# A change to a kernel

A Trainium2 kernel in Tile for eight cores. Each change is traced through the code before it is run; then its result is given, and at the end why.

## The inputs

From the reference program:

~~~python
kernel_name = 'mk_rec_standalone_d1_rec_9f20fc'
def setup_float32(seed: int = 0):
    np.random.seed(seed)
    _w = jnp.asarray
    def _rec_inputs():
        import jax
        import jax.numpy as jnp
        _rk = jax.random.key(0)
        r_sparse_embedding = -9.29491e-06 + 0.100016 * jax.random.normal(jax.random.fold_in(_rk, 1), (1024, 39, 64), jnp.float32)
        return r_sparse_embedding
    r_sparse_embedding = _rec_inputs()
    def _L0_rec_setup():
        import jax, jax.numpy as jnp
        import numpy as np
        B, F, E = (2048, 39, 64)
        HID = [64, 64, 64]
        def _cin_layer(Xk, X0, W, b):
            O = W.shape[0]
            Hk, Fdim = (Xk.shape[1], X0.shape[1])
            Wr = W.reshape(O, Hk, Fdim)
            return jnp.einsum('bhe,bfe,ohf->boe', Xk, X0, Wr) + b[None, :, None]
        key = jax.random.key(0)
        ks = jax.random.split(key, 10)
        x = jax.random.normal(ks[0], (B, F, E), dtype=jnp.float32) * 0.1
        in0, in12 = (F * F, F * HID[0])
        W0 = jax.random.normal(ks[1], (HID[0], in0), dtype=jnp.float32) * 0.02
        b0 = jnp.zeros((HID[0],), dtype=jnp.float32)
        W1 = jax.random.normal(ks[2], (HID[1], in12), dtype=jnp.float32) * 0.02
        b1 = jnp.zeros((HID[1],), dtype=jnp.float32)
        W2 = jax.random.normal(ks[3], (HID[2], in12), dtype=jnp.float32) * 0.02
        b2 = jnp.zeros((HID[2],), dtype=jnp.float32)
        fc_w = jax.random.normal(ks[4], (1, sum(HID)), dtype=jnp.float32) * 0.05
        fc_b = jnp.zeros((1,), dtype=jnp.float32)
        return {'sparse_embedding': x, 'W0': W0, 'b0': b0, 'W1': W1, 'b1': b1, 'W2': W2, 'b2': b2, 'fc_w': fc_w, 'fc_b': fc_b}
    _L0_rec_all = _L0_rec_setup()
    _L0_rec_in = {k: v for k, v in _L0_rec_all.items() if k in ('W0', 'b0', 'W1', 'b1', 'W2', 'b2', 'fc_w', 'fc_b', )}
    del _L0_rec_all
    return {
        "r_sparse_embedding": r_sparse_embedding,
        "L0_rec_W0": _L0_rec_in["W0"],
        "L0_rec_b0": _L0_rec_in["b0"],
        "L0_rec_W1": _L0_rec_in["W1"],
        "L0_rec_b1": _L0_rec_in["b1"],
        "L0_rec_W2": _L0_rec_in["W2"],
        "L0_rec_b2": _L0_rec_in["b2"],
        "L0_rec_fc_w": _L0_rec_in["fc_w"],
        "L0_rec_fc_b": _L0_rec_in["fc_b"],
    }
def setup_inputs():
    return {k: jnp.asarray(v).astype(jnp.bfloat16) for k, v in setup_float32(0).items()}
~~~

## The kernel

This version passes the check below.

~~~python
import concourse.bass as bass
from concourse import mybir
from concourse.masks import make_identity
BF = mybir.dt.bfloat16
F32 = mybir.dt.float32
MUL = mybir.AluOpType.mult
ADD = mybir.AluOpType.add
AF = mybir.ActivationFunctionType
AX = mybir.AxisListType
F, E, H = 39, 64, 64
NB = 128
N = NB * E
CH = [1024, 1024, 2048, 2048, 2048]
C0 = [sum(CH[:i]) for i in range(len(CH))]
SUB = [(c, o, min(1024, w)) for c, w in enumerate(CH) for o in range(0, w, 1024)]
NS = len(SUB)
SH = [(0, 0, 0), (22, 28, 34), (7, 16, 25), (3, 18, 33)]
PAIRS = [(0, 1), (1, 2), (0, 2), (0, 3), (1, 3), (2, 3)]
ONES = float.fromhex("0x1.007f00p+0")
R3 = 3 * F
XR = 78
def pack_runs(i, k):
    pos = []
    for j in range(3):
        d, a = (SH[k][j] - SH[i][j]) % F, SH[i][j]
        if d > 19:
            d, a = F - d, SH[k][j]
        pos.append((d, a))
    (d0, a0), (d1, a1), (d2, a2) = pos
    if d1 - d0 == d2 - d1 and a1 - a0 == a2 - a1:
        return [(0, 3, d0, a0, d1 - d0, a1 - a0)]
    if (d1 - d0) * 77 + a1 - a0 >= 0:
        return [(0, 2, d0, a0, d1 - d0, a1 - a0), (2, 1, d2, a2, 0, 0)]
    return [(0, 1, d0, a0, 0, 0), (1, 2, d1, a1, d2 - d1, a2 - a1)]
def input_shard_spec():
    return {"r_sparse_embedding": (("core_a", "core_b", "hbm"), None, None)}
def kernel(tc, ins, outs):
    nc = tc.nc
    x = ins["r_sparse_embedding"]
    W0, W1, W2 = ins["L0_rec_W0"], ins["L0_rec_W1"], ins["L0_rec_W2"]
    b0, b1, b2 = ins["L0_rec_b0"], ins["L0_rec_b1"], ins["L0_rec_b2"]
    fcw_d, fcb_d = ins["L0_rec_fc_w"], ins["L0_rec_fc_b"]
    out = outs[0]
    xv = x.rearrange("b f e -> f b e")
    xds = [nc.dram_tensor(f"xd{c}", [XR, w], BF) for c, w in enumerate(CH)]
    def xrows(c, dims, first):
        w = CH[c]
        return bass.AP(tensor=xds[c][:].tensor, offset=first * w, ap=[[s * w, n] for s, n in dims] + [[1, w]])
    with (
        tc.sbuf_pool(name="const", bufs=1) as cp,
        tc.sbuf_pool(name="res", bufs=1) as rp,
        tc.sbuf_pool(name="work", bufs=3) as wp,
        tc.sbuf_pool(name="prods", bufs=4) as qp_,
        tc.psum_pool(name="ps", bufs=7) as pp,
        tc.psum_pool(name="pf", bufs=1) as pf,
        tc.manual_schedule(),
    ):
        V, G, A, SP = nc.vector, nc.gpsimd, nc.scalar, nc.sync
        T = [rp.tile([128, 4, w], BF, name=f"T{c}") for c, w in enumerate(CH)]
        Y = rp.tile([115, N // 2], BF, name="Y")
        PQ = cp.tile([NB, 12, E], BF, name="PQ")
        pd = nc.dram_tensor("pd", [12, N], BF)
        def ones(eng, ap):
            eng.memset(ap.bitcast(F32), ONES)
        def xcols(c):
            return xv[:, C0[c] // E : (C0[c] + CH[c]) // E, :]
        def x_xd(c):
            for r in (0, F):
                SP.dma_start(out=xds[c][r : r + F, :].rearrange("f (b e) -> f b e", e=E), in_=xcols(c))
        def x_T(c):
            SP.dma_start(out=T[c][0:F, 0, :].rearrange("f (b e) -> f b e", e=E), in_=xcols(c))
        def T_xd(c, lo=0, hi=2048):
            src = T[c][0:F, 0, lo:hi]
            w, n = CH[c], hi - lo
            SP.dma_start(
                out=bass.AP(tensor=xds[c][:].tensor, offset=lo, ap=[[w, F], [F * w, 2], [1, n]]),
                in_=bass.AP(tensor=src.tensor, offset=src.offset, ap=[[src.ap[0][0], F], [0, 2], [1, n]]),
            )
        def xd_T(c, i, lo, hi):
            w = CH[c]
            def src(dims, first):
                return bass.AP(
                    tensor=xds[c][:].tensor, offset=first * w + lo, ap=[[k * w, n] for k, n in dims] + [[1, hi - lo]]
                )
            if i == 4:
                SP.dma_start(out=T[c][R3:128, 0:3, lo:hi], in_=src([(1, 11), (13, 3)], 0))
            elif i == 0 and c > 1:
                SP.dma_start(out=T[c][F:R3, 0, lo:hi], in_=src([(0, 2), (1, F)], 0))
            else:
                q = SH[i]
                SP.dma_start(out=T[c][0:R3, i, lo:hi], in_=src([(q[1] - q[0], 3), (1, F)], q[0]))
        def x_PQ(h):
            b = slice(64 * h, 64 * h + 64)
            SP.dma_start(
                out=PQ[b, 0:6, :].rearrange("b (i k) e -> b i (k e)", k=2),
                in_=bass.AP(
                    tensor=x[:, :, :].tensor, offset=(64 * h * F + 11) * E, ap=[[F * E, 64], [13 * E, 3], [1, 2 * E]]
                ),
            )
        def prod_pq(h):
            s = slice(64 * h, 64 * h + 64)
            for lo, hi, b in ((0, 4, 2), (4, 6, 0)):
                G.tensor_tensor(PQ[s, 6 + lo : 6 + hi, :], PQ[s, lo:hi, :], PQ[s, b : b + hi - lo, :], MUL)
        def PQ_pd(k, n=1):
            SP.dma_start(
                out=pd[:, 2048 * k : 2048 * (k + n)].rearrange("r (b e) -> b r e", e=E), in_=PQ[32 * k : 32 * (k + n)]
            )
        def pd_Y(k, n=1, eng=SP):
            for p in range(2):
                src = pd[:, 2048 * k : 2048 * (k + n)].rearrange("r (k p n) -> p r k n", p=2, n=1024)[p]
                r = 64 * p + F
                eng.dma_start(
                    out=Y[r : r + 12, 1024 * k : 1024 * (k + n)].rearrange("r (k n) -> r k n", n=1024), in_=src
                )
        w0f = cp.tile([H, F * F], BF, name="w0f")
        w2f = cp.tile([128, H * F // 2], BF, name="w2f")
        w1f = cp.tile([H, H * F], BF, name="w1f")
        fcw = cp.tile([128, 3], BF, name="fcw")
        bv = cp.tile([128, 3], BF, name="bv")
        fcb = cp.tile([1, 1], BF, name="fcb")
        warm_in = cp.tile([128, 512], BF, name="warm_in")
        V.memset(warm_in[:], 0.0)
        warm_ps = pp.tile([128, 512], F32, name="warm_ps", tag="a")
        def spin(n, cols=512):
            for _ in range(n):
                nc.tensor.matmul(warm_ps[:, 0:cols], lhsT=warm_in[:, 0:128], rhs=warm_in[:, 0:cols], start=True, stop=True)
        spin(9)
        x_xd(0)
        SP.dma_start(out=w0f[:], in_=W0[:, :])
        SP.dma_start(
            out=w2f[:], in_=bass.AP(tensor=W2[:, :].tensor, offset=0, ap=[[H * F // 2, 2], [H * F, H], [1, H * F // 2]])
        )
        SP.dma_start(out=w1f[:], in_=W1[:, :])
        for h in range(2):
            G.dma_start(
                out=fcw[H * h : H * h + H, :], in_=fcw_d[:, :].rearrange("a (l o) -> o (a l)", o=H),
                allow_slow_non_contiguous=True,
            )
        G.dma_start(out=bv[:, 0:1], in_=bass.AP(tensor=b0[:].tensor, offset=0, ap=[[0, 2], [1, H], [1, 1]]))
        G.dma_start(out=bv[0:H, 1:2], in_=b1[:].unsqueeze(1))
        G.dma_start(out=bv[0:H, 2:3], in_=b2[:].unsqueeze(1))
        G.dma_start(out=fcb[:], in_=fcb_d[:].unsqueeze(1))
        warm = cp.tile([1, 2], F32, name="warm")
        V.memset(warm[:], 1.0)
        A.activation(warm[0:1, 0:1], warm[0:1, 1:2], AF.Square)
        ident = cp.tile([128, 128], BF, name="ident")
        PWq = cp.tile([H, 7, 128], BF, name="PWq")
        PWr = cp.tile([H, 7, 128], BF, name="PWr")
        Z = cp.tile([128, 95], BF, name="Z")
        V.memset(Z[:], 0.0)
        V.memset(PWq[:, 3:7, :], 0.0)
        V.memset(PWr[:, 6, :], 0.0)
        ones(V, T[0][96:128, 3, :])
        sel = cp.tile([128, 2], BF, name="sel")
        V.memset(sel[:], 0.0)
        V.memset(sel[0:64, 0:1], 1.0)
        V.memset(sel[64:128, 1:2], 1.0)
        self_ = cp.tile([128, 2], F32, name="self_")
        V.tensor_copy(self_[:], sel[:])
        VV = cp.tile([H, R3], BF, name="VV")
        V.memset(VV[:], 0.0)
        make_identity(nc, ident[:])
        ones(V, T[1][96:128, 3, :])
        rest = [T[c][96:128, 3, o : o + 1024] for c in range(2, len(CH)) for o in range(0, CH[c], 1024)]
        for a in rest[:3]:
            ones(G, a)
        xd_T(0, 0, 0, 1024)
        xd_T(0, 4, 0, 1024)
        xd_T(0, 1, 0, 1024)
        xd_T(0, 2, 0, 1024)
        x_xd(1)
        x_T(2)
        xd_T(0, 3, 0, 1024)
        x_PQ(0)
        xd_T(1, 0, 0, 1024)
        xd_T(1, 4, 0, 1024)
        T_xd(2, 0, 1024)
        xd_T(1, 1, 0, 1024)
        xd_T(1, 2, 0, 1024)
        T_xd(2, 1024, 2048)
        xd_T(1, 3, 0, 1024)
        xd_T(2, 0, 0, 1024)
        xd_T(2, 4, 0, 1024)
        xd_T(2, 1, 0, 1024)
        xd_T(2, 2, 0, 1024)
        w1t = cp.tile([H, F, H], BF, name="w1t")
        w1v = w1f[:].rearrange("h (k f) -> h f k", f=F)
        G.tensor_copy(w1t[:, 24:39, :], w1v[:, 24:39, :])
        def make_D(S, D, cpy):
            st, pitch, o0 = S[:].tensor, S[:].ap[0][0], S[:].offset
            V.tensor_tensor(
                D[:, :, 0:39],
                bass.AP(tensor=st, offset=o0 + 1, ap=[[pitch, H], [1, 19], [60, 39]]),
                bass.AP(tensor=st, offset=o0 + 59, ap=[[pitch, H], [59, 19], [60, 39]]),
                ADD,
            )
            cpy(D[:, :, 39:77], D[:, :, 0:38])
        def pack(S, D, PW, lin, engs):
            st, pitch, o0 = S[:].tensor, S[:].ap[0][0], S[:].offset
            dt, dp, d0 = D[:].tensor, D[:].ap[0][0], D[:].offset
            cps = []
            for t, (i, k) in enumerate(PAIRS):
                for j, n, d, a, sd, sa in pack_runs(i, k):
                    cps.append(
                        (
                            PW[:, t, F * j : F * (j + n)].rearrange("h (j f) -> h j f", f=F),
                            bass.AP(
                                tensor=dt, offset=d0 + (d - 1) * 77 + a, ap=[[dp, H], [sd * 77 + sa, n], [1, F]]
                            ),
                        )
                    )
            c13 = d0 + 12 * 77
            cps.append((PW[:, 0:3, R3:128], bass.AP(tensor=dt, offset=c13, ap=[[dp, H], [13, 3], [1, 11]])))
            wt, wp_, w6 = PW[:].tensor, PW[:].ap[0][0], PW[:].offset + 6 * 128
            def twice(col, step, dims, src, first, sdims):
                return (
                    bass.AP(tensor=wt, offset=w6 + col, ap=[[wp_, H], [step, 2]] + dims),
                    bass.AP(tensor=src.tensor, offset=src.offset + first, ap=[src.ap[0], [0, 2]] + sdims),
                )
            cps.append(twice(45, 64, [[2, 3], [1, 2]], D[:], 12 * 77 + 11, [[13, 3], [1, 2]]))
            cps.append(twice(0, 64, [[1, F]], S[:], 0, [[60, F]]))
            if lin:
                ln = o0 + 58
                cps.append((PW[:, 3:6, R3:128], bass.AP(tensor=st, offset=ln, ap=[[pitch, H], [13 * 59, 3], [59, 11]])))
                cps.append(twice(39, 64, [[2, 3], [1, 2]], S[:], 58 + 11 * 59, [[13 * 59, 3], [59, 2]]))
            for n, (o, i) in enumerate(cps):
                e = engs[n % len(engs)]
                (e.copy if e is A else e.tensor_copy)(o, i)
        def transpose_w(PW, L, name, cpy):
            ps = pw[name]
            for t in range(7):
                nc.tensor.transpose(ps[:, t, :], PW[:, t, :], ident[0:H, 0:H])
            cpy(L[:], ps[:])
        pw = {}
        Lq = cp.tile([128, 7, H], BF, name="Lq")
        Lr = cp.tile([128, 7, H], BF, name="Lr")
        Dq = cp.tile([H, 19, 77], BF, name="Dq")
        Dr = cp.tile([H, 19, 77], BF, name="Dr")
        Sq = cp.tile([H, 58, 59], BF, name="Sq")
        Sr = cp.tile([H, 58, 59], BF, name="Sr")
        w0v = w0f[:].rearrange("o (f g) -> o f g", g=F)
        V.tensor_copy(Z[0:H, 31:32], fcw[0:H, 2:3])
        V.tensor_copy(Z[H:128, 63:64], fcw[H:128, 2:3])
        Vx = cp.tile([H, 59], BF, name="Vx")
        V.tensor_copy(Vx[:, 58:59], fcw[0:H, 1:2])
        bias = cp.tile([128, 2], F32, name="bias")
        V.tensor_copy(bias[:, 1:2], fcw[:, 0:1])
        A.copy(Sq[:, 0:39, 39:58], w0v[:, :, 0:19])
        V.tensor_copy(Sq[:, 0:39, 0:39], w0v)
        V.tensor_copy(bias[:, 0:1], bv[:, 0:1])
        V.tensor_copy(Sq[:, 39:58, 0:39], Sq[:, 0:19, 0:39])
        make_D(Sq, Dq, V.tensor_copy)
        pack(Sq, Dq, PWq, False, [V])
        vp = pp.tile([H, F], F32, name="vp", tag="a")
        for h in range(H // 2):
            nc.tensor.matmul(
                vp[:], lhsT=Z[:, 31 - h : 95 - h], rhs=w2f[:, F * h : F * h + F], start=h == 0, stop=h == H // 2 - 1
            )
        A.copy(Vx[:, 0:39], vp[:])
        A.copy(Vx[:, 39:58], vp[:, 0:19])
        A.copy(w1t[:, 8:24, :], w1v[:, 8:24, :])
        P, ps, sb = {}, {}, {}
        fy = pf.tile([128, 64 + NB], F32, name="fy")
        fin, yp = fy[:, 0:64], fy[0:1, 64 : 64 + NB]
        cvec = cp.tile([R3, 1], BF, name="cvec")
        kst = cp.tile([1, 1], F32, name="kst")
        khl = cp.tile([1, 2, 128], BF, name="khl")
        one64 = cp.tile([1, 64], BF, name="one64")
        V.memset(khl[:], 0.0)
        V.memset(one64[:], 1.0)
        nc.tensor.matmul(fin, lhsT=warm_in[:, 0:128], rhs=warm_in[:, 0:64], start=True, stop=False)
        def order(s):
            return (0, 1, 2, 3, 4, 5) if s in (1, 2, 3, 5) else (1, 2, 0, 3, 4, 5)
        def vec(s, ts=None):
            ts = ts or order(s)
            c, o, w = SUB[s]
            if s not in P:
                P[s] = qp_.tile([128, 6, 1024], BF, name="P")
            for n in ts:
                i, k = PAIRS[n]
                e = G if n == {0: 0, 1: 5, 6: 5}.get(s) else V
                cuts = [(e, 0, w)]
                if s in (2, 3, 4, 5) and n == 5:
                    cuts = [(G, 0, w // 2), (V, w // 2, w)]
                for e, a, z in cuts:
                    e.tensor_tensor(P[s][:, n, a:z], T[c][:, i, o + a : o + z], T[c][:, k, o + a : o + z], MUL)
        def squares(s):
            c, o, w = SUB[s]
            r = 64 * (s % 2)
            A.activation(Y[r : r + F, s // 2 * 1024 : s // 2 * 1024 + w], T[c][0:F, 0, o : o + w], AF.Square)
        started = set()
        def bank(nm, s):
            if (nm, s) not in ps:
                ps[nm, s] = pp.tile([128, 512], F32, name="m" + nm, tag="a")
            return ps[nm, s]
        def mm(s, nm, ts=None, last=False):
            c, o, w = SUB[s]
            hw = w // 2
            L = Lq if nm == "q" else Lr
            p = bank(nm, s)
            for n in ts or order(s):
                st = (nm, s) not in started
                started.add((nm, s))
                for hf in range(2):
                    nc.tensor.matmul(
                        p[64 * hf : 64 * hf + 64, 0:hw], lhsT=L[:, n, :], rhs=P[s][:, n, hf * hw : hf * hw + hw],
                        start=st, stop=last and n == 5,
                    )
        def mm2(s, last=False):
            for n in order(s):
                mm(s, "q", [n], last)
                mm(s, "r", [n], last)
        def half_passes(k, rparts=None):
            for nm, L in (("q", Lq), ("r", Lr)):
                for s in (2 * k, 2 * k + 1):
                    hw, st = 512, ("q", s) not in started if nm == "q" else ("r", s) not in started
                    started.add((nm, s))
                    rows = slice(64 * (s % 2), 64 * (s % 2) + 51)
                    parts = rparts if rparts and s % 2 and nm == "r" else [(bank(nm, s), 0, hw)]
                    for p, a, n in parts:
                        for hf in range(2):
                            y = 1024 * k + hf * hw + a
                            nc.tensor.matmul(
                                p[64 * hf : 64 * hf + 64, 0:n], lhsT=L[rows, 6, :], rhs=Y[rows, y : y + n],
                                start=st, stop=not st,
                            )
        def linear(s):
            c, o, w = SUB[s]
            for k in range(w // 128):
                b = (C0[c] + o) // 128 + k
                a = o + 128 * k
                nc.tensor.matmul(fin[:, b : b + 1], lhsT=T[c][0:R3, 0, a : a + 128], rhs=cvec[:], start=False, stop=False)
        def evac(s, nm):
            hw = SUB[s][2] // 2
            sb[nm, s] = wp.tile([128, 512], BF, name="s" + nm)
            k = 0 if nm == "q" else 1
            A.activation(sb[nm, s][:, 0:hw], ps[nm, s][:, 0:hw], AF.Identity, bias=bias[:, k : k + 1])
        def prod(s, eng):
            hw = SUB[s][2] // 2
            sb["p", s] = qp_.tile([128, 512], BF, name="pr")
            eng.tensor_tensor(sb["p", s][:, 0:hw], sb["q", s][:, 0:hw], sb["r", s][:, 0:hw], MUL)
        def finish(s, p=None, ks=None, m=128):
            c, o, w = SUB[s]
            p = p or sb["p", s]
            for k in ks or range(w // 256):
                b = (C0[c] + o) // 128 + k
                for r in range(0, 128, m):
                    nc.tensor.matmul(
                        fin[r : r + m, b : b + w // 256 + 1 : w // 256],
                        lhsT=p[:, 128 * k + r : 128 * k + r + m], rhs=sel[:], start=False, stop=False,
                    )
        def qmm(g):
            n = min(8, F - 8 * g)
            qp = pp.tile([H, 8, 59], F32, name=f"qp{g}", tag="a")
            for i in range(n):
                nc.tensor.matmul(qp[:, i, :], lhsT=w1t[:, 8 * g + i, :] if g else w1v[:, i, :], rhs=Vx[:], start=True, stop=True)
            (V.tensor_copy if g == 2 else A.copy)(Sr[:, 8 * g : 8 * g + n, :], qp[:, 0:n, :])
        for nm in "qr":
            pw[nm] = pp.tile([128, 7, H], BF, name="pw" + nm, tag="a")
        cb = pp.tile([R3, 2], F32, name="cb", tag="a")
        qmm(0)
        qmm(1)
        G.tensor_copy(Sr[:, 39:55, 0:39], Sr[:, 0:16, 0:39])
        qmm(2)
        G.tensor_copy(Sr[:, 55:58, 0:39], Sr[:, 16:19, 0:39])
        G.tensor_copy(
            bass.AP(tensor=VV[:].tensor, offset=VV[:].offset, ap=[VV[:].ap[0], [78, 2], [1, F]]),
            bass.AP(tensor=Vx[:].tensor, offset=Vx[:].offset, ap=[Vx[:].ap[0], [0, 2], [1, F]]),
        )
        qmm(3)
        qmm(4)
        transpose_w(PWq, Lq, "q", A.copy)
        squares(0)
        vec(0, [0, 1])
        make_D(Sr, Dr, V.tensor_copy)
        for a in rest[3:]:
            ones(G, a)
        pack(Sr, Dr, PWr, True, [V, A])
        vec(0, [2, 3, 4, 5])
        spin(2)
        mm(0, "q", [1])
        spin(3)
        transpose_w(PWr, Lr, "r", A.copy)
        mm(0, "q", [0, 2])
        mm(0, "r", [1, 0, 2])
        for n in (3, 4, 5):
            mm(0, "q", [n])
            mm(0, "r", [n])
        squares(1)
        fcbf = cp.tile([1, 1], F32, name="fcbf")
        G.tensor_copy(fcbf[:], fcb[:])
        prod_pq(0)
        vec(1)
        PQ_pd(0, 2)
        pd_Y(0, 2, eng=G)
        xd_T(2, 3, 0, 1024)
        x_T(3)
        xd_T(2, 4, 1024, 2048)
        xd_T(2, 0, 1024, 2048)
        xd_T(2, 1, 1024, 2048)
        xd_T(2, 2, 1024, 2048)
        T_xd(3, 0, 1024)
        xd_T(2, 3, 1024, 2048)
        x_T(4)
        T_xd(3, 1024, 2048)
        x_PQ(1)
        xd_T(3, 4, 0, 1024)
        mm2(1)
        nc.tensor.matmul(cb[:, 0:1], lhsT=VV[:], rhs=bv[0:H, 1:2], start=True, stop=True)
        nc.tensor.matmul(cb[0:1, 1:2], lhsT=bv[0:H, 1:2], rhs=fcw[0:H, 1:2], start=True, stop=False)
        nc.tensor.matmul(cb[0:1, 1:2], lhsT=bv[0:H, 2:3], rhs=fcw[0:H, 2:3], start=False, stop=True)
        A.copy(cvec[:], cb[:, 0:1])
        vec(2)
        V.tensor_tensor(cvec[64:R3, :], cb[64:R3, 0:1], cvec[64:R3, :], mybir.AluOpType.subtract)
        A.activation(kst[:], cb[0:1, 1:2], AF.Identity, bias=fcbf[0:1, 0:1], scale=float(E))
        V.tensor_copy(khl[:, 0, 0:128:64], kst[:].to_broadcast([1, 2]))
        V.tensor_tensor(khl[:, 1, 0:128:64], kst[:].to_broadcast([1, 2]), khl[:, 0, 0:128:64], mybir.AluOpType.subtract)
        squares(2)
        vec(3)
        squares(3)
        prod_pq(1)
        xd_T(3, 1, 0, 1024)
        for i in (2, 0):
            xd_T(3, i, 0, 1024)
        T_xd(4, 0, 1024)
        xd_T(3, 3, 0, 1024)
        xd_T(3, 4, 1024, 2048)
        for i in (0, 1, 2):
            xd_T(3, i, 1024, 2048)
        PQ_pd(2, 2)
        xd_T(3, 3, 1024, 2048)
        T_xd(4, 1024, 2048)
        xd_T(4, 4, 0, 1024)
        xd_T(4, 1, 0, 1024)
        pd_Y(2, 2)
        xd_T(4, 2, 0, 1024)
        xd_T(4, 0, 0, 1024)
        xd_T(4, 3, 0, 1024)
        xd_T(4, 4, 1024, 2048)
        for i in (1, 2, 0, 3):
            xd_T(4, i, 1024, 2048)
        mm2(2)
        for i in range(2):
            nc.tensor.matmul(fin, lhsT=khl[:, i, :], rhs=one64[:], start=False, stop=False)
        linear(0)
        linear(1)
        half_passes(0)
        mm(3, "q", [0, 1, 2])
        mm(3, "r", [0, 1, 2])
        for n in (3, 4, 5):
            mm(3, "q", [n])
            mm(3, "r", [n])
        for s in (0, 1):
            evac(s, "q")
            evac(s, "r")
        prod(0, G)
        vec(4)
        half_passes(1)
        linear(2)
        linear(3)
        squares(4)
        for s in (2, 3):
            evac(s, "q")
            evac(s, "r")
        prod(1, G)
        prod(2, G)
        vec(5)
        squares(5)
        prod(3, G)
        mm2(4)
        vec(6)
        squares(6)
        mm2(5)
        half_passes(2)
        linear(4)
        linear(5)
        for k in range(4):
            finish(k)
        for s in (4, 5):
            evac(s, "q")
            evac(s, "r")
        squares(7)
        vec(7)
        prod(4, G)
        prod(5, G)
        mm2(6)
        s = 7
        parts = [(0, 256), (256, 128), (384, 64), (448, 64)]
        bank("q", s)
        rs = [pp.tile([128, 512], F32, name="mr", tag="a") for _ in parts]
        half_passes(3, [(rs[h], a, n) for h, (a, n) in enumerate(parts)])
        linear(6)
        linear(7)
        finish(4)
        evac(6, "q")
        evac(6, "r")
        prod(6, G)
        c, o, w = SUB[s]
        def mm_part(h):
            a, n_ = parts[h]
            for n in order(s):
                for hf in range(2):
                    nc.tensor.matmul(
                        rs[h][64 * hf : 64 * hf + 64, 0:n_], lhsT=Lr[:, n, :],
                        rhs=P[s][:, n, hf * 512 + a : hf * 512 + a + n_], start=False, stop=n == 5,
                    )
        b0_ = (C0[c] + o) // E
        pr = cp.tile([128, 512], BF, name="pr7")
        mm(7, "q", last=True)
        evac(7, "q")
        fs2 = cp.tile([128, 4, 2], BF, name="fs2")
        def pr_part(h, acc=None):
            a, n = parts[h]
            V.scalar_tensor_tensor(
                pr[:, a : a + n], rs[h][:, 0:n], bias[:, 1:2], sb["q", s][:, a : a + n], ADD, MUL, accum_out=acc
            )
        acc = cp.tile([128, 2], BF, name="acc")
        finish(5, m=64)
        mm_part(0)
        pr_part(0)
        mm_part(1)
        pr_part(1)
        mm_part(2)
        pr_part(2, acc[:, 0:1])
        mm_part(3)
        pr_part(3, acc[:, 1:2])
        finish(6, m=64)
        nc.tensor.matmul(fin, lhsT=warm_in[:, 0:128], rhs=warm_in[:, 0:64], start=False, stop=True)
        fs = cp.tile([128, 64], BF, name="fs")
        A.copy(fs[:], fin)
        f2 = bank("q", 8)
        for k in range(3):
            for m in (0, 64):
                nc.tensor.matmul(
                    f2[m : m + 64, 2 * k : 2 * k + 2], lhsT=pr[:, 128 * k + m : 128 * k + m + 64], rhs=sel[:], start=True, stop=True
                )
        A.copy(fs2[:, 0:3, :], f2[:, 0:6].rearrange("p (k h) -> p k h", h=2))
        for m in range(2):
            nc.tensor.matmul(yp[:, m:NB:2], lhsT=sel[:, m : m + 1], rhs=fs[:], start=m == 0, stop=False)
        for m in range(2):
            nc.tensor.matmul(
                yp[:, b0_ : b0_ + 16].rearrange("o (h k m) -> o k h m", h=2, m=2)[:, 0:3, :, m],
                lhsT=sel[:, m : m + 1], rhs=fs2[:, 0:3, :], start=False, stop=False,
            )
        for h in range(2):
            nc.tensor.matmul(
                yp[:, b0_ + 8 * h + 6 : b0_ + 8 * h + 8], lhsT=sel[:, h : h + 1], rhs=acc[:], start=False, stop=h == 1
            )
        mine = cp.tile([1, NB], BF, name="mine")
        A.copy(mine[:], yp)
        every = cp.tile([1, 8, NB], BF, name="every")
        with tc.collective(replica_groups=[list(range(8))], shared_outs=[every[:]], sems=1) as cc:
            (recv,) = cc.sems
            cc.remote_dma_broadcast_einops(every[:], mine[:], remote_sem=recv, repeat="R p f -> S p R f")
            cc.wait_inc(recv, 16, acquire=[every[:]])
        SP.dma_start(out=out[:, :].rearrange("(r b) o -> o r b", r=8), in_=every[:])
~~~

## The check

Each version is built for the chip and then run in the instruction-level simulator with its race detector on. The run must end, and the outputs must be finite and agree with the reference within bounds. A version can fail by a data race, a semaphore race, a deadlock, NaN or inf, wrong values, a read of memory that it has not written, or a refusal by the build. The simulator fills memory that was never written with NaN and refuses most reads of bytes that still belong to an earlier tile. Tile gives a tile its slot at its first write; tiles of one tag take their slots in the order in which the code first writes them, while other ready work may be reordered; a deadlock over slots is found when the kernel is built. The race detector takes semaphore waits and drains, with what follows from them, as order. Queue order serves between TensorE's matmuls and transposes, except in the row-tile case below; on another engine it does not order a compute instruction's write after an earlier compute instruction's read, whatever the distance. It also counts as data races, when nothing orders them, two engines on one PSUM bank and 32-partition quadrant, reads included; two matmuls from different row tiles of one tiling mode into one bank and quadrant; and two Pool instructions in which different Q7 cores both read or both write the same 16 partitions, the cores being counted from each operand's start partition. A wait on an engine's compute instruction covers its earlier compute instructions. Most reads of SBUF or PSUM bytes last written under another tensor's name are refused, padding included.

## Change 1, to the kernel above

~~~diff
--- before.py
+++ after.py
@@ -270,7 +270,7 @@
         V.memset(one64[:], 1.0)
         nc.tensor.matmul(fin, lhsT=warm_in[:, 0:128], rhs=warm_in[:, 0:64], start=True, stop=False)
         def order(s):
-            return (0, 1, 2, 3, 4, 5) if s in (1, 2, 3, 5) else (1, 2, 0, 3, 4, 5)
+            return (0, 1, 2, 3, 4, 5) if s in (1, 2, 3, 4, 5) else (1, 2, 0, 3, 4, 5)
         def vec(s, ts=None):
             ts = ts or order(s)
             c, o, w = SUB[s]
@@ -379,11 +379,15 @@
         vec(0, [2, 3, 4, 5])
         spin(2)
         mm(0, "q", [1])
-        spin(3)
+        spin(2)
+        nc.tensor.matmul(cb[:, 0:1], lhsT=VV[:], rhs=bv[0:H, 1:2], start=True, stop=True)
+        nc.tensor.matmul(cb[0:1, 1:2], lhsT=bv[0:H, 1:2], rhs=fcw[0:H, 1:2], start=True, stop=False)
+        nc.tensor.matmul(cb[0:1, 1:2], lhsT=bv[0:H, 2:3], rhs=fcw[0:H, 2:3], start=False, stop=True)
+        spin(1, 384)
         transpose_w(PWr, Lr, "r", A.copy)
-        mm(0, "q", [0, 2])
-        mm(0, "r", [1, 0, 2])
-        for n in (3, 4, 5):
+        mm(0, "q", [0, 2, 3])
+        mm(0, "r", [1, 0, 2, 3])
+        for n in (4, 5):
             mm(0, "q", [n])
             mm(0, "r", [n])
         squares(1)
@@ -403,12 +407,8 @@
         xd_T(2, 3, 1024, 2048)
         x_T(4)
         T_xd(3, 1024, 2048)
-        x_PQ(1)
         xd_T(3, 4, 0, 1024)
         mm2(1)
-        nc.tensor.matmul(cb[:, 0:1], lhsT=VV[:], rhs=bv[0:H, 1:2], start=True, stop=True)
-        nc.tensor.matmul(cb[0:1, 1:2], lhsT=bv[0:H, 1:2], rhs=fcw[0:H, 1:2], start=True, stop=False)
-        nc.tensor.matmul(cb[0:1, 1:2], lhsT=bv[0:H, 2:3], rhs=fcw[0:H, 2:3], start=False, stop=True)
         A.copy(cvec[:], cb[:, 0:1])
         vec(2)
         V.tensor_tensor(cvec[64:R3, :], cb[64:R3, 0:1], cvec[64:R3, :], mybir.AluOpType.subtract)
@@ -420,20 +420,21 @@
         squares(3)
         prod_pq(1)
         xd_T(3, 1, 0, 1024)
-        for i in (2, 0):
+        for i in (0, 2):
             xd_T(3, i, 0, 1024)
+        x_PQ(1)
         T_xd(4, 0, 1024)
         xd_T(3, 3, 0, 1024)
         xd_T(3, 4, 1024, 2048)
         for i in (0, 1, 2):
             xd_T(3, i, 1024, 2048)
+        xd_T(3, 3, 1024, 2048)
         PQ_pd(2, 2)
-        xd_T(3, 3, 1024, 2048)
         T_xd(4, 1024, 2048)
         xd_T(4, 4, 0, 1024)
         xd_T(4, 1, 0, 1024)
+        xd_T(4, 2, 0, 1024)
         pd_Y(2, 2)
-        xd_T(4, 2, 0, 1024)
         xd_T(4, 0, 0, 1024)
         xd_T(4, 3, 0, 1024)
         xd_T(4, 4, 1024, 2048)
@@ -471,11 +472,11 @@
         vec(6)
         squares(6)
         mm2(5)
-        half_passes(2)
         linear(4)
         linear(5)
         for k in range(4):
             finish(k)
+        half_passes(2)
         for s in (4, 5):
             evac(s, "q")
             evac(s, "r")
~~~

### Trace

1. Hunks in order.
 - `order(s)`: s = 4 now gets (0,1,2,3,4,5). This touches the issue order of the V products and of `mm2(4)` on banks mq4, mr4.
 - `spin(3)` becomes `spin(2)`, three `cb` matmuls and `spin(1, 384)`. This touches `warm_ps`, `cb` (tag "a"), and reads of `VV`, `bv`, `fcw`.
 - `mm(0, ...)`: index 3 moves out of the loop into the list calls. Banks mq0, mr0.
 - `x_PQ(1)` leaves its place before `mm2(1)`, and the three `cb` matmuls leave theirs after it.
 - The loop `(2, 0)` becomes `(0, 2)`, and `x_PQ(1)` reappears after that loop. SBUF tile `PQ`, partitions 64 to 127.
 - `xd_T(3, 3, 1024, 2048)` goes ahead of `PQ_pd(2, 2)`, and `xd_T(4, 2, 0, 1024)` ahead of `pd_Y(2, 2)`. DRAM `pd`, tile `Y`, T[3], T[4].
 - `half_passes(2)` moves behind `finish(0..3)`. Banks mq4, mr4, mq5, mr5 and `fin`.

2. Order for s = 4. Does a start flag land on the wrong matmul? `st = (nm, s) not in started` follows the first issue, so n = 0 now starts both groups of s = 4. `mm2(4)` passes `last=False`, and the later half pass finds the keys in `started`. `vec(4)` takes the cut only at `n == 5`, split G on 0 to 512 and V on 512 to 1024, and all six products of P[4] are still written. The flags follow the new order by construction.

3. The moved `cb` matmuls. Who writes the operands? `VV` is memset on V and then filled by the `G.tensor_copy` placed before `qmm(3)`. `bv` and `fcw` come from G DMAs near the top. All are written earlier in the code than the new place. K is 64 rows from partition 0, and the outputs start at partition 0, so row and column tile agree with the old instructions.
 The second matmul's `start=True` clears bits over the bank's first quadrant only. Column 0 is already complete, and the Trainium skill's PSUM page says that only bits are cleared, not data. The third accumulates at [0,1], whose bit the second set. The values survive.

4. Slots of tag "a", seven in all. First writes by code: warm_ps 1, vp 2, qp0 to qp4 in 3 to 7, pwq after vp's release. Then mq0 takes qp0's slot, cb qp1's, pwr qp2's, mr0 qp3's and mq1 qp4's. Next mr1 takes the slot of pwq or warm_ps. Does a cycle arise from cb coming before pwr? The copies out of qp1 and qp2 into Sr stand before the new matmuls on A and V, and none of them waits for cb. cb's readers (`A.copy(cvec...)`, the V subtract, the `kst` activation) follow `mm2(1)` and do not need any later bank. When mq2 and mr2 come, warm_ps, pwq and pwr have their last uses behind them: `spin(1, 384)` and the two `cpy(L[:], ps[:])`. mr3 is the eighth main bank and needs mq0's `evac(0, "q")`; that needs `half_passes(0)`, which stands before `mm(3, ...)` on the PE queue. No cycle appears.

5. `spin(1, 384)` writes `warm_ps[:, 0:384]` from `warm_in[:, 0:384]`, within the memset 512 columns. The `mm(0, ...)` regrouping gives q the order 1, 0, 2, 3, 4, 5 and r the order 1, 0, 2, 3, 4, 5, each index once. `Lr` is read only after `transpose_w(PWr, Lr, ...)`. That is complete.

6. `x_PQ(1)`. With h = 1, `b = slice(64, 128)`, and the DMA writes `PQ[64:128, 0:6, :]`. Who else writes those bytes? `x_PQ(0)` writes partitions 0 to 63. `prod_pq(h)` writes slots 6 to 11 only: `PQ[s, 6 + lo : 6 + hi, :]`. No memset of `PQ` is printed. So `x_PQ(1)` is the sole writer of partitions 64 to 127, slots 0 to 5.

7. Where is the reader? `prod_pq(1)` has s = slice(64, 128). First trip: lo, hi, b = 0, 4, 2, reading `PQ[64:128, 0:4, :]` and `PQ[64:128, 2:6, :]` into slots 6 to 9. Second trip: 4, 6, 0, reading slots 4:6 and 0:2 into slots 10 and 11. In the new text the sequence is `squares(3)`, `prod_pq(1)`, `xd_T(3, 1, 0, 1024)`, the loop, then `x_PQ(1)`. The reader now comes before its only writer.

8. Could Tile still put the DMA first? Tile derives its dependencies from the order in which the code makes accesses. The DMA traced after the read is a write-after-read: it waits for the G products, not the reverse. The earlier call, which gave read-after-write, is deleted. So on every schedule G reads 64 partitions × 6 × 64 bf16 elements that nothing has written, and the fill there is NaN.

9. Where does it go? The products put NaN in `PQ[64:128, 6:12, :]`. `PQ_pd(2, 2)` copies `PQ[64:128]` to pd columns 4096 to 8191, and `pd_Y(2, 2)` lays them into Y columns 2048 to 4095, rows 39 to 50 and 103 to 114. `half_passes(2)` and `half_passes(3)` read rows 0 to 50 and 64 to 114. Hence s = 4 to 7 would sum NaN, and the output would carry it. The slots 0 to 5 half is correct by then, since `x_PQ(1)` still precedes `PQ_pd(2, 2)`.

10. The remaining moves. Loop (0, 2): `xd_T(3, 0, 0, 1024)` and `xd_T(3, 2, 0, 1024)` read xd rows stored by `T_xd(3, 0, 1024)` and write separate planes of T[3], so their mutual order carries nothing. `pd_Y(2, 2)` still follows `PQ_pd(2, 2)` and is tracked through pd.
 `half_passes(2)` after `finish(0..3)`: those finishes need prods 0 to 3 on G, whose evacuations come earlier, and they write `fin`, another bank. `evac(4, ...)` still follows the half pass. These places hold.

11. Weighing. One fault was found: `prod_pq(1)` reads `PQ[64:128, 0:6, :]` before any write of it, certain on every schedule. NaN in the output is its consequence and comes later; the read itself is met first. The forecast is a failure by a read of never-written memory, with NaN as the other name under which it could surface.

Verdict before the run: it reads memory that it has not written, or goes out of bounds (chance of passing: 3 in 100).

### Result

The version read memory that it had not written, or went out of bounds.

~~~text
concourse.bass_interp.WorkerFailure: Worker process crashed during simulation: 1 (exit code 1), 2 (exit code 1), 3 (exit code 1), 4 (exit code 1), 5 (exit code 1), 6 (exit code 1), 7 (exit code 1), 8 (exit code 1)
Worker 1 raised RuntimeError: Attempt to read data for sbuf tensor PQ_120 (id: 12) accessed memory that's uninitialized
(The other workers' errors are in this exception's `raised`, and on stderr.)
~~~

## Trying a fix

Step 7 found this fault: `PQ_120` is the tile `PQ`, read uninitialized in worker 1 by `prod_pq(1)`, traced before `x_PQ(1)`. A repair must restore writer before reader; moving `prod_pq(1)` behind `x_PQ(1)` keeps the DMA's later place in the SP queue.

~~~diff
--- before.py
+++ after.py
@@ -419,9 +419,9 @@
         vec(3)
         squares(3)
-        prod_pq(1)
         xd_T(3, 1, 0, 1024)
         for i in (0, 2):
             xd_T(3, i, 0, 1024)
         x_PQ(1)
+        prod_pq(1)
         T_xd(4, 0, 1024)
         xd_T(3, 3, 0, 1024)
~~~

The G products now wait for the DMA that fills `PQ[64:128, 0:6, :]`, and `PQ_pd(2, 2)` still follows them. Only SP calls lie between the old and new places, so the order on G is unchanged and no wait cycle arises. Tile count and space stay equal. The remaining risk is a fault hidden so far, in the earlier `cb` bank or the later `half_passes(2)`; the slot count and flags speak against one. Chance of passing: 91 in 100.

The patched version passed the check.

The pass confirms that the read now follows its load. The patch cures the fault and adds no order beyond that dependency; it was not run on a chip. It keeps the whole change. What it gives up is that the Pool's products, and the Pool work queued behind them, now wait for a load issued later than in the first kernel. No run tested the `cb`, `order(s)` or `half_passes(2)` hunks alone.

## Why change 1 failed

Tile builds dependencies from accesses in code order: a write makes a read wait only if the write is traced before that read. Before the change, `x_PQ(1)` stood ahead of `mm2(1)`, and so ahead of `prod_pq(1)`.

A chip would be harmed too: stale SBUF bytes would be multiplied, stored to `pd`, loaded into `Y` and summed by `half_passes(2)` and `half_passes(3)` (not run).

The trace in hindsight. The forecast was right, and by the real cause. Steps 6 to 8 decided it: the sole writer, the reader's slots, and the direction of the dependency.

The count in step 4 holds. The seven slots come to hold mq0, mr0, mq1, mr1, mq2, mr2 and mq3, so mr3 is the eighth main bank and needs the slot that `evac(0, "q")` frees. That evacuation waits for `half_passes(0)`, which stands before `mm(3, "r", [0, 1, 2])` on the TensorE queue.

The result settles the doubt of step 11 between the refused read and NaN. The patched version keeps the `cb`, slot and `half_passes(2)` moves that steps 3, 4 and 10 examined, and it passed with them in place.

To carry over. When a load is moved later in a Tile kernel, find every reader that needs the bytes it loads and check that each still comes after it in the code, because a read placed first makes the load wait for the reader.
